# A change to a kernel

A Trainium2 kernel in raw Bass for eight cores. Each change is traced through the code before it is run; then its result is given, and at the end why.

## The inputs

From the reference program:

~~~python
kernel_name = 'mk_xattn_seq_d2_seqx_r8_12c2cf'
~~~

The reference program's inputs, by name, type and shape, before any split over the cores:

~~~text
x: float32 [8, 256, 256]
ctx_2048: float32 [8, 64, 256]
mask_BxS2_ik0: int32 [8, 64]
L0_xattn_ln1_scale: float32 [256]
L0_xattn_ln1_offset: float32 [256]
L0_xattn_wq1: float32 [256, 2048]
L0_xattn_bq1: float32 [2048]
L0_xattn_wk1: float32 [256, 2048]
L0_xattn_bk1: float32 [2048]
L0_xattn_wv1: float32 [256, 2048]
L0_xattn_bv1: float32 [2048]
L0_xattn_wo1: float32 [2048, 256]
L0_xattn_bo1: float32 [256]
L0_xattn_bias_k1: float32 [1, 1, 16, 128]
L0_xattn_bias_v1: float32 [1, 1, 16, 128]
L0_xattn_ln2_scale: float32 [256]
L0_xattn_ln2_offset: float32 [256]
L0_xattn_wq2: float32 [256, 2048]
L0_xattn_bq2: float32 [2048]
L0_xattn_wk2: float32 [256, 2048]
L0_xattn_bk2: float32 [2048]
L0_xattn_wv2: float32 [256, 2048]
L0_xattn_bv2: float32 [2048]
L0_xattn_wo2: float32 [2048, 256]
L0_xattn_bo2: float32 [256]
L0_xattn_bias_k2: float32 [1, 1, 16, 128]
L0_xattn_bias_v2: float32 [1, 1, 16, 128]
L0_xattn_ln_mlp_scale: float32 [256]
L0_xattn_ln_mlp_offset: float32 [256]
L0_xattn_w_fc1: float32 [256, 1024]
L0_xattn_b_fc1: float32 [1024]
L0_xattn_w_fc2: float32 [1024, 256]
L0_xattn_b_fc2: float32 [256]
L1_xattn_q_w: float32 [256, 256]
L1_xattn_q_b: float32 [256]
L1_xattn_kv_w: float32 [256, 512]
L1_xattn_kv_b: float32 [512]
L1_xattn_out_w: float32 [256, 256]
L1_xattn_out_b: float32 [256]
L1_xattn_postnorm_w: float32 [256]
L1_xattn_mlp_w1: float32 [256, 1024]
L1_xattn_mlp_b1: float32 [1024]
L1_xattn_mlp_w2: float32 [1024, 256]
L1_xattn_mlp_b2: float32 [256]
~~~

## The kernel

This version passes the check below. Parts that the changes do not touch are left out, as marked.

~~~python
from contextlib import ExitStack
from concourse import mybir
F32 = mybir.dt.float32
F32R = mybir.dt.float32r
BF16 = mybir.dt.bfloat16
I32 = mybir.dt.int32
ALU = mybir.AluOpType
ACT = mybir.ActivationFunctionType
AX = mybir.AxisListType
P = 128
B, Q, T, D = 8, 256, 64, 256
H, K = 16, 128
LAYERS = 2
DC = D // P
QT = Q // P
T1 = T + 1
GH = 4
NG = H // GH
G = LAYERS * NG
# ... lines 20 to 24 left out
F = 4 * D
FC = F // P
H1, DH = 16, 16
# ... lines 28 to 32 left out
NR = Q + 2 * T
NORMS = 4
# ... lines 35 to 37 left out
PAIR_ROWS = 2 * DH
ROWS = len(PRODUCTS) * PAIR_ROWS
ROW_MASK = ROWS
# ... lines 41 to 76 stand in the diff
        def sb(name, shape, dt=F32, c=ctx):
            return c.enter_context(nc.sbuf_tensor(name, shape, dt))
        sems = {}
        def sem(name):
            if name not in sems:
                sems[name] = ctx.enter_context(nc.semaphore(name))
            return sems[name]
        def wait(eng, name, value):
            if value > 0:
                eng.wait_ge(sem(name), value)
        ps = ctx.enter_context(nc.psum_tensor("ps", [P, 8, 512], F32))
        x_sb = sb("x_sb", [P, QT, D])
        ctxT = sb("ctxT", [P, DC, T])
        ident = sb("ident", [P, P])
# ... lines 91 to 93 left out
        rows_bc = sb("rows_bc", [P, len(ROWS_BC), D])
# ... lines 95 to 105 left out
        warm_act = sb("warm_act", [P, 1])
        mask_i = sb("mask_i", [P, T], I32)
# ... lines 108 to 130 stand in the diff
        Qst = sb("Qst", [P, PAIRS_1, Q], F32R)
        stacker = sb("stacker", [P, 4, PM, P], F32R)
# ... lines 133 to 158 left out
        pn = sb("pn", [P, 2, QT, GH * T], c=part1)
        pT_hi = sb("pT_hi", [P, 2, PAIRS, Q], F32R, c=part1)
# ... lines 161 to 168 stand in the diff
        gT_lo = sb("gT_lo", [P, FC, Q], F32R, c=hidden)
        hidden.close()
        plat = sb("plat", [P, 2, 2, 2 * QT + 1, Q], c=part2)
        pv_raw = sb("pv_raw", [P, NG, Q], c=part2)
# ... lines 173 to 179 stand in the diff
        def out_bank(g):
            return OUTB if g < NG - 1 else OUTB_LAST
        def heads_at(e):
            return slice((1 - e) * T, (1 - e) * T + N1)
        def const(name, lo=0, hi=None):
            first, end = CONSTS[name]
            return consts[:, first + lo:(end if hi is None else first + hi)]
# ... lines 187 to 201 left out
        w_hi = [w_hi0[:], w_hi1[:]]
        w_lo = [w_lo0[:], w_lo1[:]]
        def fc1_w(w, m, f):
            return w[:, m * F + f * P:m * F + (f + 1) * P]
        def fc2_w(w, f):
            return w[:, DC * F + f * D:DC * F + (f + 1) * D]
        W_PART = tuple(slice(i * FC * D // 2, (i + 1) * FC * D // 2) for i in range(4))
        W_LOW = tuple(slice(i * D, (i + 1) * D) for i in range(2 * FC))
        W_HALF = (slice(0, DC * F), slice(DC * F, DC * F + FC * D))
# ... lines 211 to 216 stand in the diff
        def _(sp):
            def group_loads(g, kinds):
                used = {"k": "kv_mm", "v": "kv_mm", "q": "kfold_mm", "o": "vfold_mm"}
                for kind in kinds:
                    wait(sp, used[kind], g - SLOTS + 1)
                    if kind == "o":
                        wait(sp, "bvw_done", GH * (g - SLOTS + 1))
                    sp.dma_start(wring(g, kind), a["wgroups"][g, KINDS.index(kind)]
                                 ).then_inc(sem(f"w{kind}_in{g % SLOTS}"), 16)
            sp.dma_start(ctxT[:].rearrange("p c n -> p (c n)"), a["ctxT"]).then_inc(sem("ctx_in"), 16)
            sp.dma_start(x_sb[:].rearrange("p t d -> p (t d)"), a["x"]).then_inc(sem("x_in"), 16)
            group_loads(0, "k")
            sp.dma_start(consts[:], a["consts"]).then_inc(sem("const_in"), 16)
            group_loads(0, "qvo")
            group_loads(1, KINDS)
            sp.wait_ge(sem("rowc_zero"), 1)
            sp.dma_start(rowc[0:1], a["bo"]).then_inc(sem("bo_in"), 16)
            sp.dma_start(mask_i[ROW_MASK:ROW_MASK + 1], a["mask"]).then_inc(sem("mask_in"), 16)
            for g in range(2, G):
                group_loads(g, KINDS)
            def mlp_loads(n):
                sp.wait_ge(sem("kfold_mm"), SLOTS + n + 1)
                sp.wait_ge(sem("bvw_done"), GH * (SLOTS + n + 1))
                sp.wait_ge(sem("vfold_mm"), SLOTS + n + 1)
                for half in range(2):
                    sp.dma_start(w_full[n][:, W_HALF[half]], a["wmlp"][n][:, W_HALF[half]]
                                 ).then_inc(sem(f"mlpw_in{n}{half}"), 16)
            mlp_loads(0)
            sp.dma_start(l1w[:].rearrange("p a c n -> p (a c n)"), a["l1w"]).then_inc(sem("l1w_in"), 16)
            for i in range(len(ROWS_BC)):
                sp.dma_start(rows_bc[:, i, :], a["rows"][i:i + 1, :].partition_broadcast(P)).then_inc(sem("rows_in"), 16)
            mlp_loads(1)
            sp.wait_ge(sem("single_rows"), 3)
            sp.wait_ge(sem("wkl_done"), G)
            sp.wait_ge(sem("logit_mm"), G)
# ... lines 252 to 258 stand in the diff
        def _(pool):
            nc.gpsimd.memset(warm[:], 1.0).then_inc(sem("warm_done"), 1)
            nc.gpsimd.memset(ident[:], 0.0).then_inc(sem("ident_zero"), 1)
# ... lines 262 to 272 left out
            def low_weights(n, chunks):
                for c in chunks:
                    pool.wait_ge(sem("w_hi_done"), 4 * n + c // 4 + 1)
                    nc.gpsimd.tensor_tensor(w_lo[n][:, W_LOW[c]], w_full[n][:, W_LOW[c]], w_hi[n][:, W_LOW[c]].bitcast(F32),
                                            ALU.subtract).then_inc(sem(f"w_lo_done{n}"), 1)
            def query_bias(g):
                pool.wait_ge(sem("kT_done"), g + 1)
                pool.wait_ge(sem("bias_cols"), 1)
                wait(pool, "bqkl_done", g - 1)
# ... lines 282 to 287 left out
            def row_constant(g, heads=range(GH)):
                if g < NG:
                    w_in(pool, g, "o")
                    wait(pool, "rowc_done", GH * (g - 1))
# ... lines 292 to 311 left out
            pool.wait_ge(sem("hTl_done"), 2 * DC)
# ... lines 313 to 315 left out
            pool.wait_ge(sem("hTl_done"), 3 * DC)
            nc.gpsimd.memset(vctx[:], 0.0).then_inc(sem("vctx_ones"), 1)
            pool.wait_ge(sem("vctx_ones"), 1)
            for e in range(2):
                nc.gpsimd.memset(vctx[e * T:(e + 1) * T, e::2, 1, :], 1.0).then_inc(sem("vctx_ones"), 1)
            pool.wait_ge(sem("av_mm"), G)
            pool.wait_ge(sem("ident_done"), 1)
            pool.wait_ge(sem("vctx_ones"), 3)
            for e in range(2):
                wait(pool, "single_rows", e)
# ... lines 326 to 335 left out
            for j, halves in enumerate(PRODUCTS):
                for side, half in enumerate(halves):
                    nc.gpsimd.tensor_copy(stacker[:, 2 * side + half, :, j * PAIR_ROWS:(j + 1) * PAIR_ROWS],
                                          ident[:].rearrange("p (i r) -> p i r", r=PAIR_ROWS)).then_inc(sem("stacker_done"), 1)
            pool.wait_ge(sem("fc2_mm"), QT)
# ... lines 341 to 346 left out
            for m in range(DC):
                nc.gpsimd.tensor_copy(Qst[SINGLE, m * PM:(m + 1) * PM, :].rearrange("p i q -> p (i q)"),
# ... lines 349 to 363 stand in the diff
            def mm(o, w, r, start=True, stop=True, **k):
                return pe.matmul(o, w, r, start=start, stop=stop, **k)
# ... lines 366 to 371 left out
            def A(g, kinds="kv"):
                wait(pe, "kvraw_done", g)
# ... lines 374 to 382 left out
            def Tkv(g):
                pe.wait_ge(sem("kvraw_done"), g + 1)
# ... lines 385 to 394 left out
            def turn_first_values():
                pe.wait_ge(sem("kvraw_done"), 1)
# ... lines 397 to 418 left out
            def E(g):
# ... lines 420 to 423 left out
                def high(qt):
                    rows = slice(qt * P, (qt + 1) * P)
# ... lines 426 to 430 left out
                def low(qt):
                    pe.wait_ge(sem("hTl_done"), DC * (g // NG + 1))
# ... lines 433 to 451 left out
            def Gv(g):
# ... lines 453 to 456 left out
                for qt in range(QT):
                    rows = slice(qt * P, (qt + 1) * P)
# ... lines 459 to 481 left out
            def keep_warm(count, bank):
                for _ in range(count):
                    mm(ps[:, bank, :], warm[:, 0:P], warm[:])
# ... lines 485 to 497 left out
            for g in range(2, NG + 1):
                A(g); C(g - 1); Tkv(g); E(g - 1); Ft(g - 2); Bk(g); Gv(g - 2)
# ... lines 500 to 509 stand in the diff
                        pe.wait_ge(sem(f"w_lo_done{n}"), FC)
                        for h, name in enumerate(("hTh_done", "hTl_done")):
                            if any(h == rows for _, rows in passes):
                                pe.wait_ge(sem(name), DC * (LAYERS + n) + m + 1)
                    if n == 0:
                        pe.wait_ge(sem("sub_done"), G)
                    wait(pe, "gelu_done", k - 3)
                    for w, h in passes:
                        ins = mm(ps[:, FC1 + f % 4, 0:Q], fc1_w((w_hi, w_lo)[w][n], m, f), (hT_hi, hT_lo)[h][:, m, :],
                                 m == 0 and (w, h) == FC1_PASSES[0], m == DC - 1 and (w, h) == FC1_PASSES[-1])
# ... lines 520 to 535 stand in the diff
                    for m in range(DC):
                        for f in range(EARLY):
                            fc1(f, m, passes)
                for f in range(EARLY, FC + AHEAD):
                    if f < FC:
                        for m in range(DC):
                            fc1(f, m, FC1_PASSES)
                    if f >= AHEAD:
                        fc2(f - AHEAD)
            qw, kw, vw, ow = (l1w[:, i] for i in range(len(L1W)))
            def context():
                pe.wait_ge(sem("l1w_in"), 16)
                pe.wait_ge(sem("vwl_done"), G)
                for m in range(DC):
                    for c in range(DC):
                        mm(ps[:, CB, m * T:(m + 1) * T], kw[:, c, m * P:(m + 1) * P], ctxT[:, c, :], c == 0, c == DC - 1)
                for e in range(2):
                    for c in range(DC):
                        ins = mm(ps[e * T:(e + 1) * T, CB, DC * T:DC * T + D], ctxT[:, c, :], vw[:, c, :], c == 0, c == DC - 1)
# ... lines 555 to 589 stand in the diff
                for b in range(2):
# ... lines 591 to 597 stand in the diff
                for c in range(DC):
                    ins = mm(ps[:, VB, u * D:(u + 1) * D], latT[:, c, u * P:(u + 1) * P], vw[:, c, :], c == 0, c == DC - 1)
                if u == QT - 1:
                    ins.then_inc(sem("vl_mm"), 1)
            def first(n):
                i, qt = divmod(n, QT)
                if n == 0:
# ... lines 605 to 611 stand in the diff
                    pe.wait_ge(sem("qst_done"), 2)
                    pe.wait_ge(sem("kst_a_done"), 2)
                if n == QT * PM:
                    pe.wait_ge(sem("q_single"), DC)
                    pe.wait_ge(sem("qst_done"), 2 * DC)
                    pe.wait_ge(sem("kst_a_done"), 6)
                wait(pe, "mx_done", n - 1)
                for e in range(2):
                    ins = mm(ps[:, MAXB + 2 * (n % 2) + e, 0:N1], Qst[:, i, qt * P:(qt + 1) * P], Kst[:, i, e, :])
                ins.then_inc(sem("max_mm"), 1)
            def turn_max(i):
                pe.wait_ge(sem("mx_done"), QT * (i + 1))
                for qt in range(QT):
                    n = QT * i + qt
                    ins = pe.transpose(ps[:, TURN_MAX[qt], N1:N1 + P], mx1[:, n * (P - ROWS):n * (P - ROWS) + P], ident[:])
                ins.then_inc(sem("mxt_mm"), 1)
            def second(i):
# ... lines 629 to 631 left out
                keys = Kst[:, i].rearrange("p e n -> p (e n)")
# ... lines 633 to 638 left out
                wait(pe, "pctx_done", i)
                mm(ps[:, CTXB, 0:Q], keys[:, Q:Q + 2 * T], Qst[:, i, :]).then_inc(sem("ctxp_mm"), 1)
            def values(g, blocks=range(QT + 1), heads=range(GH)):
                if blocks[0] == 0:
                    pe.wait_ge(sem("plat_done"), 2 * (2 * g + heads[-1] // 2 + 1))
                    pe.wait_ge(sem("pctx_done"), 2 * g + heads[-1] // 2 + 1)
                    if out_bank(g) == OUTB:
                        wait(pe, "raw_done", g)
                    if g == 0:
                        pe.wait_ge(sem("vl_done"), 1)
                        pe.wait_ge(sem("vc_done"), 2)
# ... lines 650 to 657 left out
            def turn_values(m):
                pe.wait_ge(sem("raw_done"), 2 * m + 2)
                pe.wait_ge(sem("qmax_done"), PAIRS_1)
                wait(pe, "attn_done", m)
                for u in range(QT):
                    for g in range(2):
                        ins = pe.transpose(ps[:, TURN_PV, u * D + g * P:u * D + (g + 1) * P],
                                           pv_raw[:, 2 * m + g, u * P:(u + 1) * P], ident[:])
                ins.then_inc(sem("pv_turned"), 1)
            def turn_attn(m):
                pe.wait_ge(sem("attn_done"), m + 1)
                wait(pe, "aT_done", m)
# ... lines 670 to 680 stand in the diff
                if i in SECOND_BEFORE:
                    second(SECOND_BEFORE[i])
# ... lines 683 to 688 left out
            turn_max(PAIRS_1 - 1)
            values(2, (0,))
            second(PAIRS_1 - 1)
# ... lines 692 to 707 stand in the diff
            turn_attn(0)
            residual_rows(0)
# ... lines 710 to 716 left out
        def _(act):
            A_ = nc.scalar.activation
            def wk_hi(g):
                act.wait_ge(sem("kfold_mm"), g + 1)
                wait(act, "logit_mm", g - NG + 1)
                A_(WK_hi[:, g % NG], fold_banks, ACT.Copy).then_inc(sem("wkh_done"), 1)
            def kv_out(g):
                act.wait_ge(sem("kv_mm"), g + 1)
                wait(act, "kvt_mm", g - 1)
                A_(kv_raw[:, g % 2], ps[:, KV, :], ACT.Copy).then_inc(sem("kvraw_done"), 1)
            def bqk_high(g):
                act.wait_ge(sem("bqk_done"), g + 1)
                wait(act, "logit_mm", g - NG + 1)
                A_(bqk_hi[:, g % NG], bqk[:, g % 2], ACT.Copy).then_inc(sem("bqkh_done"), 1)
            def weighted_bias(g, heads):
# ... lines 732 to 734 left out
                for h in heads:
                    A_(bvw[:, g % 2, h], wring(g, "o")[:, h * D:(h + 1) * D], ACT.Copy,
                       scale=const("biasv", g * GH + h, g * GH + h + 1)).then_inc(sem("bvw_done"), 1)
            def vw_hi(g):
                act.wait_ge(sem("vfold_mm"), g + 1)
                wait(act, "av_mm", g - NG + 1)
                A_(VW_hi[:, g % NG].rearrange("p j d -> p (j d)"), ps[:, VWB, :], ACT.Copy).then_inc(sem("vwh_done"), 1)
            def exp(g):
                act.wait_ge(sem("sub_done"), g + 1)
                A_(p_sb[:, g % 2], p_sb[:, g % 2], ACT.Exp, scale=float(K) ** -0.5).then_inc(sem("exp_done"), 1)
# ... lines 745 to 748 left out
            def turned_norm(n):
                act.wait_ge(sem("h_mm"), n + 1)
                first = CONSTS["norm"][0] + n * 2 * DC
                for dst, made in ((hT_hi, "hTh_done"), (hT, "hT_done")):
                    for m in range(DC):
                        A_(dst[:, m, :], ps[:, TURN, m * Q:(m + 1) * Q], ACT.Identity, scale=consts[:, first + m:first + m + 1],
                           bias=consts[:, first + DC + m:first + DC + m + 1]).then_inc(sem(made), 1)
# ... lines 756 to 758 left out
            def sum_kept(n):
                act.wait_ge(sem("stats_done"), QT * (n + 1))
                A_(x_sb[:].rearrange("p t d -> p (t d)"), ps[:, AV, :], ACT.Copy).then_inc(sem("sum_kept"), 1)
            def w_high(n, part):
                act.wait_ge(sem(f"mlpw_in{n}{part // 2}"), 16)
                A_(w_hi[n][:, W_PART[part]], w_full[n][:, W_PART[part]], ACT.Copy).then_inc(sem("w_hi_done"), 1)
# ... lines 765 to 767 left out
            A_(kv_raw[:, 0, 0:GH * T], ps[:, KV, 0:GH * T], ACT.Copy).then_inc(sem("k_first_raw"), 1)
# ... lines 769 to 771 left out
            A_(kv_raw[:, 0, GH * T:], ps[:, KV, GH * T:], ACT.Copy).then_inc(sem("kvraw_done"), 1)
# ... lines 773 to 782 left out
            act.wait_ge(sem("w_lo_done0"), 2 * FC)
# ... lines 784 to 786 left out
            def mlp(n, func):
                turned_norm(LAYERS + n)
                b1 = CONSTS["b1"][0] + n * FC
                if n:
                    act.wait_ge(sem("o_mm"), NG)
# ... lines 792 to 799 stand in the diff
                       ).then_inc(sem("gelu_done"), 1)
                    if n == 0 and f in W_HIGH_AFTER:
                        w_high(1, W_HIGH_AFTER.index(f))
            act.wait_ge(sem("av_mm"), G)
# ... lines 804 to 816 stand in the diff
                    A_(Qst[0:ROWS, m * PM + 2 * b:m * PM + 2 * b + 2, :].rearrange("p i q -> p (i q)"), ps[0:ROWS, QS[m] + b, :], ACT.Copy
                       ).then_inc(sem("qst_done"), 1)
            def k_stacked(m, half):
                act.wait_ge(sem("ks_mm"), 2 * m + half + 1)
# ... lines 821 to 827 stand in the diff
                wait(act, "o_mm", g - 1)
                for e in range(2):
                    act.wait_ge(sem("lat_mm"), 2 * i + e + 1)
                    A_(plat[:, g % 2, s, e * QT:(e + 1) * QT, :].rearrange("p c q -> p (c q)"), ps[:, SECOND + e, :], ACT.Exp,
                       scale=1.0 / DH).then_inc(sem("plat_done"), 1)
                act.wait_ge(sem("ctxp_mm"), i + 1)
                A_(plat[:, g % 2, s, 2 * QT, :], ps[:, CTXB, 0:Q], ACT.Exp, scale=1.0 / DH).then_inc(sem("pctx_done"), 1)
            def raw(g):
                act.wait_ge(sem("o_mm"), g + 1)
                A_(pv_raw[:, g, :], ps[:, out_bank(g), 0:Q], ACT.Copy).then_inc(sem("raw_done"), 1)
            def turned_attn(m):
                act.wait_ge(sem("attn_turned"), m + 1)
                A_(aT[:, m, :], ps[:, TURN_ATTN, 0:Q], ACT.Copy).then_inc(sem("aT_done"), 1)
# ... lines 841 to 848 left out
            for u in range(QT):
                act.wait_ge(sem("y_mm"), u + 1)
                A_(squares[:, u, :], ps[:, YB[u], 0:D], ACT.Square, scale=float(D) ** -0.5, accum_out=meansq[:, u, :]
# ... lines 852 to 857 stand in the diff
            def kv_turned(g):
                dve.wait_ge(sem("kvt_mm"), g + 1)
                for n, (dst, bias, made) in enumerate(((kT[:, heads_of(g), 0:T], const("bk"), "kT_done"),
                                                       (vT[:, heads_of(g % NG), :], bvd[:], "vT_done"))):
                    V.tensor_tensor(dst,
                                    ps[:, kv_bank(g), n * GH * T:(n + 1) * GH * T].rearrange("p (h t) -> p h t", t=T),
                                    bias[:, heads_of(g)].unsqueeze(2).broadcast_to([P, GH, T]), ALU.add).then_inc(sem(made), 1)
            def first_turned(n, bank, turned, dst, bias, made):
                dve.wait_ge(sem(turned), 1)
                V.tensor_tensor(dst[:, heads_of(0), 0:T],
                                ps[:, bank, n * GH * T:(n + 1) * GH * T].rearrange("p (h t) -> p h t", t=T),
                                bias[:, heads_of(0)].unsqueeze(2).broadcast_to([P, GH, T]), ALU.add).then_inc(sem(made), 1)
# ... lines 870 to 883 left out
            def maxima(g):
                dve.wait_ge(sem("logit_mm"), g + 1)
                V.tensor_reduce(mx[:, g % 2], by_head(log_banks), AX.X, ALU.max).then_inc(sem("mxl_done"), 1)
# ... lines 887 to 891 left out
            def sums(g):
                dve.wait_ge(sem("exp_done"), g + 1)
                V.tensor_reduce(sm[:, g % 2], by_head(p_sb[:, g % 2]), AX.X, ALU.add).then_inc(sem("sum_done"), 1)
# ... lines 895 to 901 left out
            x_sum = ps[:, AV, :].rearrange("p (t d) -> p t d", t=QT)
# ... lines 903 to 913 left out
            def norm_rows(n):
                dve.wait_ge(sem("rstd_done"), n + 1)
                wait(dve, "h_mm", n)
                if 0 < n < NORMS - 1:
                    dve.wait_ge(sem("sum_kept"), n)
# ... lines 919 to 925 left out
            def norm_halves(n):
                for m in range(DC):
                    dve.wait_ge(sem("hT_done"), DC * n + m + 1)
                    V.tensor_tensor(hT_lo[:, m, :], hT[:, m, :], hT_hi[:, m, :].bitcast(F32), ALU.subtract
                                    ).then_inc(sem("hTl_done"), 1)
# ... lines 931 to 934 left out
            V.tensor_tensor(bvd[:], const("bv"), const("biasv"), ALU.subtract).then_inc(sem("bvd_done"), 1)
# ... lines 936 to 949 left out
            row = slice(ROW_MASK, ROW_MASK + 1)
            V.tensor_copy(mask_f[row], mask_i[row]).then_inc(sem("mask_step"), 1)
            dve.wait_ge(sem("mask_step"), 1)
            V.tensor_scalar(mask_g[row], mask_f[row], 0.0, MASKED, ALU.is_equal, ALU.mult).then_inc(sem("mask_done"), 1)
# ... lines 954 to 975 stand in the diff
                    V.tensor_copy(gT_hi[:, f, :], gT[:, f, :]).then_inc(sem("gTh_done"), 1)
# ... lines 977 to 1002 stand in the diff
                    V.tensor_scalar(Kst[0:ROWS, i, e, :], ps[0:ROWS, KS[0][0] + i, heads_at(e)], const("head", e, e + 1)[0:ROWS], None,
                                    ALU.mult).then_inc(sem("kst_d_done"), 1)
            def latent_values():
                dve.wait_ge(sem("vl_mm"), 1)
                dve.wait_ge(sem("vlat_ones"), 1)
                for u in range(QT):
                    ins = V.tensor_tensor(vlat[:, u, :, 0, :], ps[:, VB, u * D:(u + 1) * D].rearrange("p (h d) -> p h d", d=DH),
                                          vb3, ALU.add)
                ins.then_inc(sem("vl_done"), 1)
            def maximum(n):
                i, qt = divmod(n, QT)
                dve.wait_ge(sem("max_mm"), n + 1)
                V.tensor_reduce(max_slots[:, n, 1:3], ps[:, MAXB + 2 * (n % 2):MAXB + 2 * (n % 2) + 2, 0:N1], AX.X, ALU.max
                                ).then_inc(sem("mx_done"), 1)
            def max_rows(i):
# ... lines 1018 to 1020 left out
                    dve.wait_ge(sem("max_mm"), QT * (i + 2))
# ... lines 1022 to 1033 stand in the diff
                V.reciprocal(rsum[:, m], heads[:, :, :, DH]).then_inc(sem("rsum_done"), 1)
                dve.wait_ge(sem("rsum_done"), m + 1)
                V.tensor_tensor(attn[:, m].rearrange("p u (h d) -> p u h d", d=DH), heads[:, :, :, 0:DH],
# ... lines 1037 to 1043 stand in the diff
    from concourse.bass_utils import run_bass_kernel_spmd
    v = {k: np.asarray(x) for k, x in inputs.items()}
    l0, l1 = "L0_xattn_", "L1_xattn_"
    def cols(w):
        return w.reshape(-1, P).T
# ... lines 1049 to 1055 left out
        groups.append(np.stack([k_rows[kind] for kind in KINDS], 1))
    per_layer = lambda name: np.concatenate([cols(v[f"{l0}{name}{n + 1}"].reshape(-1)) for n in range(LAYERS)], 1)
    norms = [(v[f"{l0}ln{n}_scale"], v[f"{l0}ln{n}_offset"]) for n in ("1", "2", "_mlp")]
    norms.append((v[l1 + "postnorm_w"], np.zeros(D, np.float32)))
    packed = {
        "bk": per_layer("bk"), "bv": per_layer("bv"), "biask": per_layer("bias_k"), "biasv": per_layer("bias_v"),
# ... lines 1062 to 1067 stand in the diff
    shared = {
# ... lines 1069 to 1075 stand in the diff
                                                    v[l1 + "out_w"])], 1),
    }
    shared = {k: np.ascontiguousarray(x) for k, x in shared.items()}
    in_maps = [{**shared, "x": np.ascontiguousarray(rows_of(v["x"][b])), "ctxT": np.ascontiguousarray(rows_of(v["ctx_2048"][b].T)),
                "mask": np.ascontiguousarray(v["mask_BxS2_ik0"][b:b + 1])} for b in range(B)]
# ... lines 1081 to 1087 left out
~~~

## The check

Each version is built for the chip and then run in the instruction-level simulator with its race detector on. The run must end, and the outputs must be finite and agree with the reference within bounds. A version can fail by a data race, a semaphore race, a deadlock, NaN or inf, wrong values, a read of memory that it has not written, or a refusal by the build. The simulator fills memory that was never written with NaN and refuses most reads of bytes that still belong to an earlier tile. The race detector takes semaphore waits and drains, with what follows from them, as order. Queue order serves between TensorE's matmuls and transposes, except in the row-tile case below; on another engine it does not order a compute instruction's write after an earlier compute instruction's read, whatever the distance. It also counts as data races, when nothing orders them, two engines on one PSUM bank and 32-partition quadrant, reads included; two matmuls from different row tiles of one tiling mode into one bank and quadrant; and two Pool instructions in which different Q7 cores both read or both write the same 16 partitions, the cores being counted from each operand's start partition. A wait on an engine's compute instruction covers its earlier compute instructions. Most reads of SBUF or PSUM bytes last written under another tensor's name are refused, padding included.

## Change 1, to the kernel above

~~~diff
--- before.py
+++ after.py
@@ -41,36 +41,35 @@
 ROW_MAX = ROWS + 1
 SINGLE = slice(ROWS, P)
 KV, FOLD, LOG, VWB, TURN, AV = 0, 1, 3, 5, 6, 7
-FC1, FC2 = 1, (0, 6)
+FC1, FC2 = 1, (0, 7)
 CB = 5
-QB, KB, VB = (7, 6), (0, 1), 4
-LATB = (4, 5)
+QB, KB, VB = (7, 7), (0, 6), 4
 QS = (4, 6)
 KS = ((2, 6), (4, 6))
 MAXB, SECOND, CTXB, OUTB = 0, 4, 6, 7
 TURN_MAX = (2, 3)
 TURN_PV, TURN_ATTN = 2, 3
-OUTB_LAST, YB, FREE = 1, (0, 7), 5
-WARM_BANK = (KV, FREE)
+OUTB_LAST, YB, FREE = 1, (0, 7), 1
 TURNS = [("h", 0), ("kv", 0), ("kv", 1), ("kv", 2), ("p", 0), ("kv", 3), ("p", 1), ("kv", 4), ("p", 2), ("p", 3), ("kv", 5),
          ("h", 1), ("kv", 6), ("p", 4), ("p", 5), ("p", 7), ("h", 2)]
 FC1_PASSES = [(0, 0), (1, 0), (0, 1)]
 AHEAD, EARLY = 4, 3
-W_HIGH_AFTER = (2, 3, 4, 5)
+W_HIGH_AFTER, CONTEXT_AFTER = (2, 3, 4, 5), 3
 SECOND_BEFORE = {3: 1, 4: 2, 5: 3}
 SECOND_AFTER = {2: 0, 5: 4, 6: 5, 7: 6}
 VALUES = {4: (0, (0,)), 5: (0, (1, 2)), 6: (1, (0, 1)), 7: (1, (2,))}
 WARM_UP = 16
 WARM_FOLD = 2
-WARM_NORM, WARM_TURN = (5, 8), 3
+WARM_NORM, WARM_TURN = 8, (3, 0)
 CONSTS = {}
 _at = 0
 for _name, _width in (("bk", LAYERS * H), ("bv", LAYERS * H), ("biask", LAYERS * H), ("biasv", LAYERS * H),
-                      ("bq", LAYERS * H), ("norm", NORMS * 2 * DC), ("b1", 2 * FC), ("qb", DC), ("kb", DC), ("head", 2)):
+                      ("bq", LAYERS * H), ("norm", NORMS * 2 * DC), ("b1", 2 * FC), ("qb", DC), ("kb", DC), ("b20", DC), ("b21", DC), ("ob", DC),
+                      ("head", 2)):
     CONSTS[_name] = (_at, _at + _width)
     _at += _width
 NCONST = _at
-ROWS_BC = ("b2_0", "b2_1", "vb", "ob")
+ROWS_BC = ("vb",)
 L1W = ("q", "k", "v", "o")
 def build_program(nc, a, out):
     with ExitStack() as ctx:
@@ -108,23 +107,17 @@
         mask_f = sb("mask_f", [P, T])
         mask_g = sb("mask_g", [P, T])
         l1w = sb("l1w", [P, len(L1W), DC, D])
+        w_hi0 = sb("w_hi0", [P, 2 * FC * D], F32R)
         mlp0 = ExitStack()
-        w_hi0 = sb("w_hi0", [P, 2 * FC * D], F32R, c=mlp0)
         w_lo0 = sb("w_lo0", [P, 2 * FC * D], F32R, c=mlp0)
         mlp0.close()
-        q_all = sb("q_all", [P, DC, Q])
-        q_hi = sb("q_hi", [P, DC, Q], F32R)
-        q_lo = sb("q_lo", [P, DC, Q], F32R)
-        latT = sb("latT", [P, DC, Q])
-        k_all = sb("k_all", [P, DC, Q])
-        k_hi = sb("k_hi", [P, DC, NR], F32R)
-        k_lo = sb("k_lo", [P, DC, NR], F32R)
         vlat = sb("vlat", [P, QT, H1, 2, DH])
         mx1 = sb("mx1", [P, ROWS + QT * PAIRS_1 * (P - ROWS)])
         attn = sb("attn", [P, DC, QT, P])
         aT = sb("aT", [P, DC, Q])
         squares = sb("squares", [P, QT, D])
         out_sb = sb("out_sb", [P, QT, D])
+        lat_ob = sb("lat_ob", [P, DC, Q])
         ring_s = ExitStack()
         ring_0 = sb("ring_0", [P, len(KINDS), GW], c=ring_s)
         ring_s.close()
@@ -161,8 +154,6 @@
         pT_lo = sb("pT_lo", [P, 2, PAIRS, Q], F32R, c=part1)
         part1.close()
         part2 = ExitStack()
-        xb = sb("xb", [P, QT, D], c=part2)
-        lat = sb("lat", [P, QT, D], c=part2)
         hidden = ExitStack()
         gT = sb("gT", [P, FC, Q], c=hidden)
         gT_hi = sb("gT_hi", [P, FC, Q], F32R, c=hidden)
@@ -173,7 +164,12 @@
         Kst = sb("Kst", [P, PAIRS_1, 2, N1], F32R, c=part2)
         single = sb("single", [P, 2, N1], c=part2)
         vctx = sb("vctx", [P, H1, 2, DH], c=part2)
-        kctx = sb("kctx", [P, DC, T], c=part2)
+        latT = sb("latT", [P, DC, Q], c=part2)
+        lat_b2 = sb("lat_b2", [P, DC, Q], c=part2)
+        q_hi = sb("q_hi", [P, DC, Q], F32R, c=part2)
+        q_lo = sb("q_lo", [P, DC, Q], F32R, c=part2)
+        k_hi = sb("k_hi", [P, DC, NR], F32R, c=part2)
+        k_lo = sb("k_lo", [P, DC, NR], F32R, c=part2)
         rsum = sb("rsum", [P, DC, QT, HH], c=part2)
         part2.close()
         block = ctx.enter_context(nc.Block())
@@ -211,6 +207,10 @@
         out_dram = out.rearrange("(t p) d -> p t d", p=P)
         def by_head(t):
             return t.rearrange("p t (h k) -> p t h k", k=T1)
+        def context_columns(t, m):
+            return t[:, m, :].rearrange("p (a t) -> p a t", t=T)[:, 0::NR // T - 1]
+        def context_keys(m):
+            return ps[:, CB, m * T:(m + 1) * T].unsqueeze(1).broadcast_to([P, 2, T])
         log_banks = ps[:, LOG:LOG + QT, 0:GC]
         fold_banks = ps[:, FOLD:FOLD + DC, 0:GC]
         @block.sync
@@ -252,7 +252,7 @@
             sp.dma_start(Kst[SINGLE].bitcast(F32), single[SINGLE].unsqueeze(1).broadcast_to([P - ROWS, PAIRS_1, 2, N1])
                          ).then_inc(sem("kconst_in"), 16)
             for qt in range(QT):
-                sp.wait_ge(sem("out_made"), qt + 1)
+                sp.wait_ge(sem(f"out_made{qt}"), 1)
                 sp.dma_start(out_dram[:, qt, :], out_sb[:, qt, :]).then_inc(sem("out_done"), 16)
             sp.wait_ge(sem("out_done"), 16 * QT)
         @block.gpsimd
@@ -349,15 +349,11 @@
                                       ident[SINGLE, ROW_MASK:ROW_MASK + 1].broadcast_to([P - ROWS, PM * Q])
                                       ).then_inc(sem("q_single"), 1)
                 pool.wait_ge(sem("q_single"), m + 1)
-                if m == 0:
-                    for full, high, low, name in ((k_all[:, 1, :], k_hi[:, 1, T:T + Q], k_lo[:, 1, T:T + Q], "k"),
-                                                  (q_all[:, 1, :], q_hi[:, 1, :], q_lo[:, 1, :], "q")):
-                        pool.wait_ge(sem(f"{name}_all"), DC)
-                        nc.gpsimd.tensor_copy(high, full).then_inc(sem(f"{name}1_hi"), 1)
-                        pool.wait_ge(sem(f"{name}1_hi"), 1)
-                        nc.gpsimd.tensor_tensor(low, full, high.bitcast(F32), ALU.subtract).then_inc(sem(f"{name}1_lo"), 1)
-                        pool.wait_ge(sem(f"{name}1_lo"), 1)
             low_weights(1, range(2 * FC))
+            pool.wait_ge(sem("latT_done"), DC)
+            for dst, bias in ((lat_ob, "ob"), (lat_b2, "b21")):
+                nc.gpsimd.tensor_tensor(dst[:], latT[:], const(bias).unsqueeze(2).broadcast_to([P, DC, Q]), ALU.add
+                                        ).then_inc(sem("lat_biased"), 1)
             root(3)
         @block.tensor
         def _(pe):
@@ -500,10 +496,28 @@
             R(0); Ft(3); A(5); Gv(3); Tkv(5); C(4); Bk(5); turn_norm(1)
             A(6); E(4); Tkv(6); C(5); E(5); Bk(6); Ft(4); A(7); E(6); Tkv(7); C(6); Bk(7); Ft(5); Gv(4); E(7)
             Ft(6); C(7); Gv(5); R(1); Ft(7); Gv(6); Gv(7)
+            def residual_turned():
+                pe.wait_ge(sem("sum_kept"), LAYERS)
+                pe.wait_ge(sem("kvraw_done"), G)
+                for m in range(DC):
+                    for u in range(QT):
+                        mm(ps[:, FC2[m], u * P:(u + 1) * P], x_sb[:, u, m * P:(m + 1) * P], ident[:], u == 0, False,
+                           skip_group_check=True)
+            def residual_out():
+                pe.wait_ge(sem("lat_biased"), 2)
+                for u in range(QT):
+                    for m in range(DC):
+                        mm(ps[:, FC2[u], m * P:(m + 1) * P], lat_b2[:, m, u * P:(u + 1) * P], ident[:], m == 0, False,
+                           skip_group_check=True)
             def mlp(n):
-                keep_warm(WARM_NORM[n], WARM_BANK[n])
+                if n:
+                    keep_warm(WARM_NORM, FREE)
+                else:
+                    residual_turned()
                 turn_norm(LAYERS + n)
-                keep_warm(WARM_TURN, WARM_BANK[n])
+                if n:
+                    residual_out()
+                keep_warm(WARM_TURN[n], FREE)
                 def fc1(f, m, passes):
                     k = n * FC + f
                     if f == 0:
@@ -520,16 +534,17 @@
                     if m == DC - 1 and (w, h) == FC1_PASSES[-1]:
                         ins.then_inc(sem("fc1_mm"), 1)
                 def fc2(f):
-                    if f == 0:
-                        if n == 0:
-                            pe.wait_ge(sem("kvraw_done"), G)
                     pe.wait_ge(sem(f"w_lo_done{n}"), FC + f + 1)
                     pe.wait_ge(sem("gTl_done"), n * FC + f + 1)
-                    for qt in range(QT):
-                        rows = slice(qt * P, (qt + 1) * P)
-                        for j, (g, w) in enumerate(((gT_hi, w_hi), (gT_lo, w_hi), (gT_hi, w_lo))):
-                            ins = mm(ps[:, FC2[qt], 0:D], g[:, f, rows], fc2_w(w[n], f), f == 0 and j == 0,
-                                     f == FC - 1 and j == 2)
+                    products = ((gT_hi, w_hi), (gT_lo, w_hi), (gT_hi, w_lo))
+                    for u in range(DC if n == 0 else QT):
+                        part = slice(u * P, (u + 1) * P)
+                        for j, (g, w) in enumerate(products):
+                            last = f == FC - 1 and j == 2
+                            if n == 0:
+                                ins = mm(ps[:, FC2[u], 0:Q], fc2_w(w[n], f)[:, part], g[:, f, :], False, last, skip_group_check=True)
+                            else:
+                                ins = mm(ps[:, FC2[u], 0:D], g[:, f, part], fc2_w(w[n], f), False, last, skip_group_check=True)
                         if f == FC - 1:
                             ins.then_inc(sem("fc2_mm"), 1)
                 for passes in (FC1_PASSES[:2], FC1_PASSES[2:]):
@@ -555,35 +570,40 @@
                 ins.then_inc(sem("vc_mm"), 1)
             context()
             mlp(0)
-            pe.wait_ge(sem("kctx_done"), 1)
-            pe.wait_ge(sem("vc_done"), 2)
-            for u in range(QT):
-                pe.wait_ge(sem("lat_done"), u + 1)
-                for m in range(DC):
-                    ins = pe.transpose(ps[:, LATB[m], u * P:(u + 1) * P], lat[:, u, m * P:(m + 1) * P], ident[:])
-                    if u == QT - 1:
-                        ins.then_inc(sem("lat_t_mm"), 1)
-            pe.wait_ge(sem("latT_done"), DC)
-            for m in range(DC):
-                for bank, w, made in ((KB[m], kw, "kk_mm"), (QB[m], qw, "q_mm")):
-                    for c in range(DC):
-                        ins = mm(ps[:, bank, 0:Q], w[:, c, m * P:(m + 1) * P], latT[:, c, :], c == 0, c == DC - 1)
-                    ins.then_inc(sem(made), 1)
+            def keys(m):
+                if m:
+                    pe.wait_ge(sem("hTl_done"), DC * (LAYERS + 1))
+                else:
+                    pe.wait_ge(sem("latT_done"), DC)
+                for c in range(DC):
+                    ins = mm(ps[:, KB[m], 0:Q], kw[:, c, m * P:(m + 1) * P], latT[:, c, :], c == 0, c == DC - 1)
+                ins.then_inc(sem("kk_mm"), 1)
+            def queries(m):
+                if m:
+                    pe.wait_ge(sem("q_lo"), 1)
+                for c in range(DC):
+                    ins = mm(ps[:, QB[m], 0:Q], qw[:, c, m * P:(m + 1) * P], latT[:, c, :], c == 0, c == DC - 1)
+                ins.then_inc(sem("q_mm"), 1)
             def stack_q(m):
-                pe.wait_ge(sem(f"q{m}_lo"), 1)
+                pe.wait_ge(sem("q_lo"), m + 1)
                 if m:
                     pe.wait_ge(sem("kst_a_done"), 2)
+                else:
+                    pe.wait_ge(sem("kc_lo"), DC)
+                    pe.wait_ge(sem("vc_done"), 2)
                 for i in range(PM):
                     for n, part in enumerate((q_hi, q_lo)):
                         ins = mm(ps[:, QS[m] + i // 2, (i % 2) * Q:(i % 2 + 1) * Q], stacker[:, n, i, :], part[:, m, :], n == 0, n == 1)
                     if i % 2:
                         ins.then_inc(sem("qs_mm"), 1)
             def stack_k(m, half):
-                pe.wait_ge(sem(f"k{m}_lo"), 1)
+                pe.wait_ge(sem("k_lo"), m + 1)
                 pe.wait_ge(sem("kc_lo"), DC)
                 pe.wait_ge(sem("stacker_done"), 2 * len(PRODUCTS))
                 if m == 0:
-                    wait(pe, "q_all", DC * half)
+                    if half:
+                        pe.wait_ge(sem("k_lo"), DC)
+                        pe.wait_ge(sem("q_lo"), DC)
                 else:
                     pe.wait_ge(sem("qst_done"), 2 * (1 + half))
                     pe.wait_ge(sem("vl_done"), 1)
@@ -591,7 +611,6 @@
                     for n, part in enumerate((k_hi, k_lo)):
                         ins = mm(ps[:, KS[m][half] + b, 0:NR], stacker[:, 2 + n, 2 * half + b, :], part[:, m, :], n == 0, n == 1)
                 ins.then_inc(sem("ks_mm"), 1)
-            stack_k(0, 0); stack_q(0); stack_k(0, 1)
             def latent_values(u):
                 if u == 0:
                     pe.wait_ge(sem("qst_done"), 1)
@@ -605,7 +624,6 @@
                     pe.wait_ge(sem("kconst_in"), 16)
                     pe.wait_ge(sem("q_single"), 1)
                     pe.wait_ge(sem("qst_done"), 1)
-                    pe.wait_ge(sem("k_all"), DC)
                 if n in (0, QT):
                     pe.wait_ge(sem("kst_d_done"), 2 * i + 2)
                 if n == 2 * QT:
@@ -670,11 +688,13 @@
                 for u in range(QT):
                     ins = pe.transpose(ps[:, TURN_ATTN, u * P:(u + 1) * P], attn[:, m, u, :], ident[:])
                 ins.then_inc(sem("attn_turned"), 1)
-            first(0); latent_values(0)
+            keys(0); queries(0); stack_k(0, 0); stack_q(0)
+            first(0); keys(1)
             pe.wait_ge(sem("kst_d_done"), 4)
-            first(1); latent_values(1)
-            first(2); stack_q(1); turn_max(0); first(3)
-            stack_k(1, 0); stack_k(1, 1)
+            first(1); queries(1)
+            first(2); latent_values(0); latent_values(1); stack_k(0, 1)
+            turn_max(0); first(3)
+            stack_q(1); stack_k(1, 0); stack_k(1, 1)
             first(4)
             for i in range(2, PAIRS_1):
                 turn_max(i - 1); first(2 * i + 1)
@@ -692,16 +712,17 @@
             values(2, (1, 2))
             turn_values(0)
             def residual_rows(u):
-                pe.wait_ge(sem("xb_done"), 2)
+                pe.wait_ge(sem("lat_biased"), 1)
                 if u == 0:
                     pe.wait_ge(sem("mx_done"), QT * PAIRS_1)
                 else:
                     pe.wait_ge(sem("raw_done"), NG - 1)
-                mm(ps[:, YB[u], 0:D], ident[:], xb[:, u, :], True, False)
+                for m in range(DC):
+                    mm(ps[:, YB[u], m * P:(m + 1) * P], lat_ob[:, m, u * P:(u + 1) * P], ident[:], m == 0, False, skip_group_check=True)
             def out_rows(c):
                 pe.wait_ge(sem("aT_done"), c + 1)
                 for u in range(QT):
-                    ins = mm(ps[:, YB[u], 0:D], aT[:, c, u * P:(u + 1) * P], ow[:, c, :], False, c == DC - 1)
+                    ins = mm(ps[:, YB[u], 0:D], aT[:, c, u * P:(u + 1) * P], ow[:, c, :], False, c == DC - 1, skip_group_check=True)
                     if c == DC - 1:
                         ins.then_inc(sem("y_mm"), 1)
             values(NG - 1)
@@ -792,8 +813,7 @@
                 else:
                     act.wait_ge(sem("vc_mm"), 1)
                     for m in range(DC):
-                        ins = A_(kctx[:, m, :], ps[:, CB, m * T:(m + 1) * T], ACT.Identity, bias=const("kb", m, m + 1))
-                    ins.then_inc(sem("kctx_done"), 1)
+                        A_(context_columns(k_hi, m), context_keys(m), ACT.Identity, bias=const("kb", m, m + 1)).then_inc(sem("kc_hi"), 1)
                 for f in range(FC):
                     act.wait_ge(sem("fc1_mm"), n * FC + f + 1)
                     A_(gT[:, f, :], ps[:, FC1 + f % 4, 0:Q], func, bias=consts[:, b1 + f:b1 + f + 1]
@@ -804,13 +824,14 @@
             act.wait_ge(sem("vareps_done"), LAYERS + 1)
             mlp(0, ACT.Gelu)
             A_(warm_act[:], ones[:, 0:1], ACT.Exp)
-            act.wait_ge(sem("lat_t_mm"), 1)
-            A_(latT[:, 0, :], ps[:, LATB[0], 0:Q], ACT.Copy).then_inc(sem("latT_done"), 1)
-            for m in range(DC):
+            act.wait_ge(sem("fc2_mm"), 1)
+            A_(latT[:, 0, :], ps[:, FC2[0], 0:Q], ACT.Identity, bias=const("b20", 0, 1)).then_inc(sem("latT_done"), 1)
+            def key_half(m):
                 act.wait_ge(sem("kk_mm"), m + 1)
-                A_(k_all[:, m, :], ps[:, KB[m], 0:Q], ACT.Identity, bias=const("kb", m, m + 1)).then_inc(sem("k_all"), 1)
+                A_(k_hi[:, m, T:T + Q], ps[:, KB[m], 0:Q], ACT.Identity, bias=const("kb", m, m + 1)).then_inc(sem("k_hi"), 1)
+            def query_half(m):
                 act.wait_ge(sem("q_mm"), m + 1)
-                A_(q_all[:, m, :], ps[:, QB[m], 0:Q], ACT.Identity, bias=const("qb", m, m + 1)).then_inc(sem("q_all"), 1)
+                A_(q_hi[:, m, :], ps[:, QB[m], 0:Q], ACT.Identity, bias=const("qb", m, m + 1)).then_inc(sem("q_hi"), 1)
             def q_stacked(m):
                 for b in range(2):
                     act.wait_ge(sem("qs_mm"), 2 * m + b + 1)
@@ -821,7 +842,7 @@
                 for e in range(2):
                     A_(Kst[0:ROWS, m * PM + 2 * half:m * PM + 2 * half + 2, e, :], ps[0:ROWS, KS[m][half]:KS[m][half] + 2, heads_at(e)], ACT.Copy,
                        scale=const("head", e, e + 1)[0:ROWS]).then_inc(sem("kst_a_done"), 1)
-            q_stacked(0); k_stacked(0, 1)
+            key_half(0); query_half(0); q_stacked(0); key_half(1); query_half(1); k_stacked(0, 1)
             q_stacked(1); k_stacked(1, 0); k_stacked(1, 1)
             def exps(i):
                 g, s = divmod(i, 2)
@@ -852,6 +873,8 @@
                    ).then_inc(sem("square_done"), 1)
             A_(warm_act[:], ones[:, 0:1], ACT.Gelu_apprx_tanh)
             mlp(1, ACT.Gelu_apprx_tanh)
+            act.wait_ge(sem("fc2_mm"), DC + QT)
+            A_(out_sb[:, 1, :], ps[:, FC2[1], 0:D], ACT.Copy).then_inc(sem("out_made1"), 1)
         @block.vector
         def _(dve):
             V = nc.vector
@@ -954,22 +977,22 @@
             maxima(4); less_max(4); kv_turned(6); sums(4); weights(4); vw_lo(5); maxima(5); less_max(5); wk_lo(6); sums(5)
             pt_lo(4); weights(5); maxima(6); kv_turned(7); less_max(6); vw_lo(6); sums(6); wk_lo(7); weights(6); pt_lo(5)
             maxima(7); less_max(7); pt_lo(6); sums(7); weights(7); vw_lo(7); pt_lo(7)
-            vb_row, ob_row = rows_bc[:, 2, :], rows_bc[:, 3, :]
-            vb3 = vb_row.rearrange("p (h d) -> p h d", d=DH)
-            def mlp(n, src, dst, made):
+            vb3 = rows_bc[:, 0, :].rearrange("p (h d) -> p h d", d=DH)
+            def context_rows():
+                for m in range(DC):
+                    dve.wait_ge(sem("kc_hi"), m + 1)
+                    V.scalar_tensor_tensor(context_columns(k_lo, m), context_keys(m), const("kb", m, m + 1),
+                                           context_columns(k_hi, m).bitcast(F32), ALU.add, ALU.subtract).then_inc(sem("kc_lo"), 1)
+                dve.wait_ge(sem("rows_in"), 16 * len(ROWS_BC))
+                dve.wait_ge(sem("vctx_ones"), 3)
+                for e in range(2):
+                    rows = slice(e * T, (e + 1) * T)
+                    V.tensor_tensor(vctx[rows, e::2, 0, :],
+                                    ps[rows, CB, DC * T:DC * T + D].rearrange("p (h d) -> p h d", d=DH)[:, e::2],
+                                    vb3[rows, e::2], ALU.add).then_inc(sem("vc_done"), 1)
+            def mlp(n):
                 norm_rows(LAYERS + n)
-                dve.wait_ge(sem("rows_in"), 16 * len(ROWS_BC))
                 norm_halves(LAYERS + n)
-                V.tensor_tensor(xb[:], src, rows_bc[:, n, :].unsqueeze(1).broadcast_to([P, QT, D]), ALU.add
-                                ).then_inc(sem("xb_done"), 1)
-                if n == 0:
-                    dve.wait_ge(sem("kctx_done"), 1)
-                    dve.wait_ge(sem("vctx_ones"), 3)
-                    for e in range(2):
-                        rows = slice(e * T, (e + 1) * T)
-                        V.tensor_tensor(vctx[rows, e::2, 0, :],
-                                        ps[rows, CB, DC * T:DC * T + D].rearrange("p (h d) -> p h d", d=DH)[:, e::2],
-                                        vb3[rows, e::2], ALU.add).then_inc(sem("vc_done"), 1)
                 for f in range(FC):
                     k = n * FC + f + 1
                     dve.wait_ge(sem("gelu_done"), k)
@@ -977,26 +1000,21 @@
                     dve.wait_ge(sem("gTh_done"), k)
                     V.tensor_tensor(gT_lo[:, f, :], gT[:, f, :], gT_hi[:, f, :].bitcast(F32), ALU.subtract
                                     ).then_inc(sem("gTl_done"), 1)
-                dve.wait_ge(sem("xb_done"), 2 * n + 1)
-                for qt in range(QT):
-                    dve.wait_ge(sem("fc2_mm"), QT * n + qt + 1)
-                    V.tensor_tensor(dst[:, qt, :], ps[:, FC2[qt], 0:D], xb[:, qt, :], ALU.add).then_inc(sem(made), 1)
+                    if n == 0 and f == CONTEXT_AFTER:
+                        context_rows()
             norm_stats(2)
-            mlp(0, x_sum, lat, "lat_done")
-            dve.wait_ge(sem("lat_t_mm"), 2)
-            V.tensor_copy(latT[:, 1, :], ps[:, LATB[1], 0:Q]).then_inc(sem("latT_done"), 1)
-            def halves(full, high, low, name, count):
-                V.tensor_copy(high, full).then_inc(sem(f"{name}_hi"), 1)
-                dve.wait_ge(sem(f"{name}_hi"), count)
-                V.tensor_tensor(low, full, high.bitcast(F32), ALU.subtract).then_inc(sem(f"{name}_lo"), 1)
-            dve.wait_ge(sem("kctx_done"), 1)
-            for m in range(DC):
-                both = [part[:, m, :].rearrange("p (a t) -> p a t", t=T)[:, 0::NR // T - 1] for part in (k_hi, k_lo)]
-                halves(kctx[:, m, :].unsqueeze(1).broadcast_to([P, 2, T]), *both, "kc", m + 1)
-            dve.wait_ge(sem("k_all"), 1)
-            halves(k_all[:, 0, :], k_hi[:, 0, T:T + Q], k_lo[:, 0, T:T + Q], "k0", 1)
-            dve.wait_ge(sem("q_all"), 1)
-            halves(q_all[:, 0, :], q_hi[:, 0, :], q_lo[:, 0, :], "q0", 1)
+            mlp(0)
+            dve.wait_ge(sem("fc2_mm"), DC)
+            V.tensor_scalar(latT[:, 1, :], ps[:, FC2[1], 0:Q], const("b20", 1, 2), None, ALU.add).then_inc(sem("latT_done"), 1)
+            def key_half(m):
+                dve.wait_ge(sem("k_hi"), m + 1)
+                V.scalar_tensor_tensor(k_lo[:, m, T:T + Q], ps[:, KB[m], 0:Q], const("kb", m, m + 1),
+                                       k_hi[:, m, T:T + Q].bitcast(F32), ALU.add, ALU.subtract).then_inc(sem("k_lo"), 1)
+            def query_half(m):
+                dve.wait_ge(sem("q_hi"), m + 1)
+                V.scalar_tensor_tensor(q_lo[:, m, :], ps[:, QB[m], 0:Q], const("qb", m, m + 1), q_hi[:, m, :].bitcast(F32),
+                                       ALU.add, ALU.subtract).then_inc(sem("q_lo"), 1)
+            key_half(0); query_half(0)
             dve.wait_ge(sem("ks_mm"), 1)
             for i in range(2):
                 for e in range(2):
@@ -1022,12 +1040,10 @@
                 V.tensor_scalar(Qst[SINGLE, i, :].rearrange("p (t q) -> p t q", t=QT), ps[SINGLE, TURN_MAX[0]:TURN_MAX[1] + 1, N1:N1 + P],
                                 -1.0, None, ALU.mult).then_inc(sem("qmax_done"), 1)
             dve.wait_ge(sem("mx_zero"), 2)
-            maximum(0); maximum(1); latent_values()
+            maximum(0); key_half(1); maximum(1); query_half(1); latent_values()
             for i in range(1, PAIRS_1):
                 maximum(2 * i); max_rows(i - 1); maximum(2 * i + 1)
             max_rows(PAIRS_1 - 1)
-            dve.wait_ge(sem("lat_done"), QT)
-            V.tensor_tensor(xb[:], lat[:], ob_row.unsqueeze(1).broadcast_to([P, QT, D]), ALU.add).then_inc(sem("xb_done"), 1)
             for m in range(DC):
                 dve.wait_ge(sem("pv_turned"), m + 1)
                 heads = ps[:, TURN_PV, :].rearrange("p (u h r) -> p u h r", u=QT, r=2 * DH)
@@ -1037,7 +1053,9 @@
                                 rsum[:, m].unsqueeze(3).broadcast_to([P, QT, HH, DH]), ALU.mult).then_inc(sem("attn_done"), 1)
             dve.wait_ge(sem("square_done"), QT)
             V.tensor_scalar(vareps[:], meansq[:], RMS_EPS, None, ALU.add).then_inc(sem("vareps_done"), 1)
-            mlp(1, lat[:], out_sb, "out_made")
+            mlp(1)
+            dve.wait_ge(sem("fc2_mm"), DC + 1)
+            V.tensor_copy(out_sb[:, 0, :], ps[:, FC2[0], 0:D]).then_inc(sem("out_made0"), 1)
 def kernel(**inputs):
     import numpy as np
     import concourse.bacc as bacc
@@ -1062,6 +1080,7 @@
         "bq": per_layer("bq"), "norm": np.concatenate([cols(s) for pair in norms for s in pair], 1),
         "b1": np.concatenate([cols(v[l0 + "b_fc1"]), cols(v[l1 + "mlp_b1"])], 1),
         "qb": cols(v[l1 + "q_b"]), "kb": cols(v[l1 + "kv_b"][0::2]),
+        "b20": cols(v[l0 + "b_fc2"]), "b21": cols(v[l1 + "mlp_b2"]), "ob": cols(v[l1 + "out_b"]),
         "head": np.stack([(np.arange(P) // DH % 2 == e).astype(np.float32) for e in range(2)], 1),
     }
     rows_of = lambda w: w.reshape(-1, P, w.shape[-1]).transpose(1, 0, 2).reshape(P, -1)
@@ -1069,7 +1088,7 @@
         "wgroups": np.concatenate(groups, 0),
         "bo": np.stack([v[f"{l0}bo{n + 1}"] for n in range(LAYERS)]).reshape(1, LAYERS, D),
         "consts": np.concatenate([packed[name] for name in CONSTS], 1),
-        "rows": np.stack([v[l0 + "b_fc2"], v[l1 + "mlp_b2"], v[l1 + "kv_b"][1::2], v[l1 + "out_b"]]),
+        "rows": v[l1 + "kv_b"][1::2].reshape(1, D),
         "wmlp": np.stack([np.concatenate([rows_of(v[a]), rows_of(v[b])], 1)
                           for a, b in ((l0 + "w_fc1", l0 + "w_fc2"), (l1 + "mlp_w1", l1 + "mlp_w2"))]),
         "l1w": np.concatenate([rows_of(w) for w in (v[l1 + "q_w"], v[l1 + "kv_w"][:, 0::2], v[l1 + "kv_w"][:, 1::2],
~~~

### Trace

1. Hunks in order.
- FC2 becomes banks (0,7), QB (7,7), KB (0,6), FREE 1. Constants b20, b21, ob are added and `ROWS_BC` shrinks to one row.
- `w_hi0` leaves `mlp0`; `q_all`, `k_all`, `kctx`, `xb`, `lat` go; `lat_ob` joins the main stack; `latT`, `lat_b2`, `q_hi/lo`, `k_hi/lo` move into `part2`.
- Pool computes `lat_ob` and `lat_b2`. Residuals enter PSUM by identity matmuls, and layer 0's fc2 is computed transposed.
- `keys`, `queries`, `stack_*` and `latent_values` are reordered; ACT and DVE make the halves straight from PSUM.
- Output stores wait on `out_made0` and `out_made1`.

2. Overlay of `w_lo0` (16384 B). Do its successors fit in time? With ROWS 96: `vlat` 4096, `mx1` 2432, five tensors of 2048 (attn, aT, squares, out_sb, lat_ob) make 16768 B. `lat_ob` is written by Pool after `latT_done` 2, which follows `fc2_mm` 2, so every fc2 read of `w_lo0` is over. `w_hi0` now has private bytes. The permanent part changes by 2048 - 3072 + 24 B.

3. `part2`. gT, gT_hi, gT_lo take 24576 B; plat 20480 plus pv_raw 4096 cover exactly these. Kst, single and vctx follow, then the six new tensors. mlp(1) rewrites gT only over plat and pv_raw, so `lat_b2` survives. The context part of `k_hi` is written by ACT after `act.wait_ge(sem("av_mm"), G)` and after `h_mm` 3, so layer work on part1 is finished. `part2` grows by 9728 B; part1's list is left out, so no total can be formed.

4. Layer 0 residual, banks 0 and 7. `x_sb[:, u, m*P:(m+1)*P]` against ident gives [feature m, token u]; start is true at u=0 only. The u=1 block meets cleared bits and overwrites. fc2 then has `fc2_w(...)[:, part]` stationary and `g[:, f, :]` moving, output [feature, 256 tokens], start False: bits are set, so it adds. The Trainium skill's PSUM page states this per-bank rule. Between them PE writes banks 6 and 1-4 only; `keep_warm(3, FREE)` clears bank 1 alone.

5. Who still reads banks 0 and 7 then? Bank 0: `kvraw_done` G covers ACT's `kv_out` reads; the later readers are behind `vT_done` G in `Ft(6)` (`kv_turned(7)`) and `ptl_done` 7 in `Gv(6)` (`pt_hi(6)`, `pt_lo(6)`). Bank 7: DVE statistics precede `stats_done`, ACT's copy precedes `sum_kept` 2. Does `norm_rows(2)` read bank 7 afterwards? Its body is left out. It waits `sum_kept` n exactly for n=1,2, which fits reading ACT's `x_sb` copy, but would also fit avoiding a bank clash. Not decidable from print; it remains a doubt.

6. Context bank 5. ACT reads m=0 then m=1. DVE's first `kc_lo` waits only `kc_hi` 1: can it meet ACT's m=1 read in the bank? `context_rows` runs at f=3, after `gelu_done` 4; those gelus follow both reads on ACT, so that wait covers them. `vc_done` reads follow. `context_columns` picks blocks 0 and 5 of 6, the two ends of NR=384.

7. New operands. `scalar_tensor_tensor` has one PSUM tensor, a pointer scalar and an SBUF tensor, all starting at partition 0: (psum + bias) - high. ACT writes F32R highs as Copy did for others. Pool's adds are SBUF only. Semaphore and tensor names coincide for `k_hi`, as `k_all` did before.

8. latT. `fc2_mm` goes 1 (u=0), 2 (u=1). ACT reads bank 0 at 1; DVE reads bank 7 at 2. `latT_done` 2 needs both. keys(0) overwrites bank 0 and queries(0) bank 7 only after that.

9. Run of the attention start.
- stack_k(0,0), banks 2,3: `k_lo` 1, `kc_lo` 2. stack_q(0), banks 4,5: `q_lo` 1, `vc_done` 2.
- first(0), banks 0,1: bank 0 was released by `k_lo` 1; bank 1's gelu reads by `gTl_done` 8. keys(1), bank 6: `hTl_done` 6 covers both ACT turns.
- first(1), banks 2,3: `kst_d_done` 4. queries(1), bank 7: `q_lo` 1.
- first(2): `mx_done` 1. latent_values, bank 4: `qst_done` 1. stack_k(0,1), banks 6,7: `k_lo` 2 and `q_lo` 2.
- stack_q(1), banks 6,7: `kst_a_done` 2. stack_k(1,0), banks 4,5: `qst_done` 2, `vl_done`. stack_k(1,1): `qst_done` 4.

10. Can these waits form a cycle? DVE: maximum(0), key_half(1), maximum(1), query_half(1), latent_values. They need `max_mm` 1, `k_hi` 2, `max_mm` 2, `q_hi` 2, `vl_mm`. PE supplies first(0), keys(1), first(1), queries(1), first(2), latent values in that order; first(2) needs only maximum(0). ACT's sequence matches `kk_mm`, `q_mm`, `qs_mm`, `kk_mm`, `q_mm`, `ks_mm` 2. PE's stack_k(0,1) needs `q_lo` 2, supplied before DVE waits `vl_mm`. No cycle. max_rows(0) waits `max_mm` 4; first(3) needs only `mx_done` 2 after turn_max(0).

11. Removed waits. `k_all` DC in first(0) guarded bank 1 as the old KB[1]; KB[1] is now 6. Pool's removed waits served the copies removed with them. `xb_done` is replaced by `lat_biased`: residual_rows wants 1 (lat_ob), residual_out 2 (lat_b2), and Pool writes in that order. Pool reaches it after `w_hi_done`, all given in mlp(0).

12. Tail. keep_warm(8, bank 1) in mlp(1): bank 1 held out_bank(3), read by raw(3); turn_values(1) waited `raw_done` 4. residual_out writes banks 0,7 = YB after turn_norm(3), whose transposes need the normalised rows, made after the YB reads. Layout: `lat_b2[:, m, u*P...]` transposed is [token u, feature m], matching fc2's normal form. The result is lat + b21 + mlp, as before. DVE stores at `fc2_mm` 3 and ACT at 4, each with its own semaphore and store.

13. The ob path: `residual_rows` starts at m=0 only, then `out_rows` adds; no other start touches banks 0 or 7 between. `rows_in` reaches 16 with one row, and `rows` is [1, D]. Host constants follow the CONSTS order by name.

14. Weighing. No printed line shows a fault. Residual doubts are the unseen source of `norm_rows(2)` (bank 7) and the space in part2. The riskiest new access is the residual write to bank 7, closed by `pe.wait_ge(sem("sum_kept"), LAYERS)` if the rows are normalised from `x_sb`. The forecast is a pass, with a data race as the main alternative.

Verdict before the run: it passes the check (chance of passing: 75 in 100).

### Result

The version passed the check. It also gave the right result on a Trainium2 chip.

## Why change 1 passed

A near version failed with a data race:

~~~text
RaceCondition: Single-core race (core 0)
READ(ring_0) without proper synchronization with prior op WRITE(w_lo0) which is Pool instruction #60, but this READ is only synchronized with Pool instructions through #58.
Prior Instruction I-280 :  PL TensorTensor wait:S[w_hi_done]>=1 out=[dt.float32r@w_lo0_set:[[4096, 128], [1, 256]]] in=[dt.float32@ring_0_set:[[4096, 128], [1, 256]], dt.float32@w_hi0_set:[[4096, 128], [1, 256]]] op=AluOpType.subtract  update:S[w_lo_done0]++1
[cut]
~~~

From that version to this one:

~~~diff
--- before.py
+++ after.py
@@ -108,6 +108,6 @@
         mask_g = sb("mask_g", [P, T])
         l1w = sb("l1w", [P, len(L1W), DC, D])
+        w_hi0 = sb("w_hi0", [P, 2 * FC * D], F32R)
         mlp0 = ExitStack()
-        w_hi0 = sb("w_hi0", [P, 2 * FC * D], F32R, c=mlp0)
         w_lo0 = sb("w_lo0", [P, 2 * FC * D], F32R, c=mlp0)
         mlp0.close()
@@ -118,4 +118,5 @@
         squares = sb("squares", [P, QT, D])
         out_sb = sb("out_sb", [P, QT, D])
+        lat_ob = sb("lat_ob", [P, DC, Q])
         ring_s = ExitStack()
         ring_0 = sb("ring_0", [P, len(KINDS), GW], c=ring_s)
@@ -165,5 +166,4 @@
         vctx = sb("vctx", [P, H1, 2, DH], c=part2)
         latT = sb("latT", [P, DC, Q], c=part2)
-        lat_ob = sb("lat_ob", [P, DC, Q], c=part2)
         lat_b2 = sb("lat_b2", [P, DC, Q], c=part2)
         q_hi = sb("q_hi", [P, DC, Q], F32R, c=part2)
~~~

The easiest place to break is the overlay behind `mlp0.close()`. Later main-stack tensors reuse its bytes, and `ring_0` follows them. The near version's Pool instruction reads `ring_0_set` and writes `w_lo0_set`. By `low_weights`, that input is `w_full[0]`, so layer 0's MLP weights sit in `ring_0` while their low halves are made.

With ROWS taken as 96 (PRODUCTS is left out) and no padding, `vlat` through `out_sb` take 4096 + 2432 + 4 × 2048 = 14720 B. In the near version `mlp0` held `w_hi0` and `w_lo0`, 32768 B. `ring_0` thus began at 14720 and ran to 31104, across most of `w_lo0` (16384 to 32768). A low-half write then lands on bytes of `ring_0` that are still to be read. The reader is cut off. It may be ACT's `w_high(0, part)`, since Pool is already writing at `w_hi_done` 1, or Pool's own next chunk: chunk c writes from byte 1664 + 1024c of `ring_0`, which reaches the source bytes of chunks c + 1 and c + 2.

Here `w_hi0` is allocated before `mlp0`, and `lat_ob` stands before `ring_0`. `mlp0` is 16384 B and its successors take 16768 B, so `ring_0` clears `w_lo0` by 384 B.

The earlier passing kernel had 31104 B of successors under 32768 B. Only chunks 14 and 15 of `w_lo0` reached the first 1664 B of `ring_0`, and `4 * n + c // 4 + 1` made them wait for `w_hi_done` 4, after ACT's four reads.

The trace in hindsight. The forecast was right. Step 2 came closest: it formed the deciding 16768 B beside `w_lo0`'s 16384 B, but used them only to time `lat_ob`'s first write. It never asked where `ring_0` begins, so the real risk, `ring_0` under `w_lo0`, was not closed. Steps 8 to 10 do close the reordered attention start. Step 5 rested on the left-out body of `norm_rows`; the pass shows no bank 7 race there in the simulator. Step 3's open space total is settled, since the version built. Step 2's 2432 B for `mx1` rests on ROWS being 96, which the printed lines do not fix.

To carry over. When tensors move into or out of a closed allocation stack, add up its bytes and those of its successors, and check that the next live buffer, here `ring_0` holding the MLP weights, starts past any tensor still being written, or that the writes which reach it wait for the last reads of those bytes.
